# A change to a kernel

A Trainium2 kernel in raw Bass for eight cores. Each change is traced through the code before it is run; then its result is given, and at the end why.

## The inputs

From the reference program:

~~~python
kernel_name = 'mk_seq_postln_d1_jaxref_1024_4a6212'
def setup_inputs(seed: int = 0):
    np.random.seed(seed)
    _w = jnp.asarray
    def _L0_attn_setup():
        import jax, jax.numpy as jnp
        import numpy as np
        import math
        D_MODEL = 1024
        EMB = 1024
        key = jax.random.key(seed)
        ks = jax.random.split(key, 9)
        s = 1.0 / math.sqrt(EMB)
        x = jax.random.normal(ks[0], (4, 2048, EMB), dtype=jnp.float32)
        W1 = jax.random.uniform(ks[1], (EMB, EMB), minval=-s, maxval=s)
        b1 = jax.random.uniform(ks[2], (EMB,), minval=-s, maxval=s)
        W2 = jax.random.uniform(ks[3], (EMB, EMB), minval=-s, maxval=s)
        b2 = jax.random.uniform(ks[4], (EMB,), minval=-s, maxval=s)
        W3 = jax.random.uniform(ks[5], (EMB, EMB), minval=-s, maxval=s)
        b3 = jax.random.uniform(ks[6], (EMB,), minval=-s, maxval=s)
        W4 = jax.random.uniform(ks[7], (EMB, EMB), minval=-s, maxval=s)
        b4 = jax.random.uniform(ks[8], (EMB,), minval=-s, maxval=s)
        return {'x': x, 'W1': W1, 'b1': b1, 'W2': W2, 'b2': b2, 'W3': W3, 'b3': b3, 'W4': W4, 'b4': b4}
    _L0_attn_in = _L0_attn_setup()
    def _L0_ffn_setup():
        import jax, jax.numpy as jnp
        import numpy as np
        EPS = 1e-08
        key = jax.random.key(seed)
        kx, kw = jax.random.split(key)
        x = jax.random.normal(kx, (8, 4096, 1024), dtype=jnp.float32)
        weight = jax.random.normal(kw, (1024, 1024), dtype=jnp.float32) * (1.0 / np.sqrt(1024))
        return {'x': x, 'weight': weight}
    _L0_ffn_in = _L0_ffn_setup()
    _d = {
        "L0_attn_x": _L0_attn_in["x"],
        "L0_attn_W1": _L0_attn_in["W1"],
        "L0_attn_b1": _L0_attn_in["b1"],
        "L0_attn_W2": _L0_attn_in["W2"],
        "L0_attn_b2": _L0_attn_in["b2"],
        "L0_attn_W3": _L0_attn_in["W3"],
        "L0_attn_b3": _L0_attn_in["b3"],
        "L0_attn_W4": _L0_attn_in["W4"],
        "L0_attn_b4": _L0_attn_in["b4"],
        "L0_ffn_weight": _L0_ffn_in["weight"],
    }
    _x0 = _d["L0_attn_x"]
    _d["L0_attn_x"] = jax.random.normal(jax.random.fold_in(jax.random.key(seed), 1), (16, 4096, 1024), dtype=_x0.dtype)
    del _x0
    return _d
~~~

## The kernel

This version passes the check below. Parts that the changes do not touch are left out, as marked.

~~~python
import numpy as np
import ml_dtypes
from contextlib import ExitStack
import concourse.bass as bass
import concourse.mybir as mybir
from concourse.bass_utils import run_bass_kernel_spmd
from concourse.alu_op_type import AluOpType
F32 = mybir.dt.float32
BF16 = mybir.dt.bfloat16
FP8 = mybir.dt.float8e4
AX = mybir.AxisListType.X
AF = mybir.ActivationFunctionType
ADD, SUB, MUL = AluOpType.add, AluOpType.subtract, AluOpType.mult
MAXO, MINO = AluOpType.max, AluOpType.min
C1 = float(3 << 22)
NEG_BIG = -3.0e38
INV32 = 0.03125
INV127 = float(np.float32(1.0) / np.float32(127.0))
INVN = float(np.float32(1.0) / np.float32(1048576.0))
EPS_LN = 1e-5
EPS_Q = 1e-8
# ... lines 22 to 28 stand in the diff
    def ext(name, shape, dt=F32):
        return nc.dram_tensor(name, shape, dt, kind="ExternalInput").ap()
    def scratch(name, shape, dt):
        return nc.dram_tensor(name, shape, dt, kind="Internal").ap()
    xt = ext("xt", [B * S, D])
    xf = ext("xf", [B * D, S])
    w1t, w2t, w3t, w4 = (ext("w1t", [D, D]), ext("w2t", [D, D]),
                         ext("w3t", [D, D]), ext("w4", [D, D]))
    wt = ext("wt", [D, D])
    b1h, b2h, b3h = ext("b1h", [128, 8]), ext("b2h", [128, 8]), ext("b3h", [128, 8])
    b4h = ext("b4h", [128, D])
    out = nc.dram_tensor("out", [B * S, D], F32, kind="ExternalOutput").ap()
    qts = scratch("qts", [B * 8 * 128, S], BF16)
    abh = scratch("abh", [128, 8 * D], BF16)
    wvh = scratch("wvh", [128, 8 * D], BF16)
    ctx = ExitStack()
    with ctx:
        def sem(name):
            return ctx.enter_context(nc.semaphore(name))
        def sems(name, n):
            return [sem("%s%d" % (name, i)) for i in range(n)]
        def sb(name, shape, dt=F32, c=ctx):
            return c.enter_context(nc.sbuf_tensor(name, shape, dt))
        const_ld, b4_ld = sem("const_ld"), sem("b4_ld")
# ... lines 53 to 59 stand in the diff
        qt_ld, res_ld = sems("qt_ld", 2), sems("res_ld", 2)
        pt_ld, aqt_ld = sems("pt_ld", 4), sem("aqt_ld")
        o_st = sems("o_st", 2)
        fold_mm, foldv_mm = sem("fold_mm"), sem("foldv_mm")
        bias_mm, wmean_mm = sem("bias_mm"), sem("wmean_mm")
        p_mm, s_mm, pv_mm, ffn_mm = sem("p_mm"), sem("s_mm"), sem("pv_mm"), sem("ffn_mm")
        v_step = sem("v_step")
        vecs_dv, c_dv, bo_dv = sem("vecs_dv"), sem("c_dv"), sem("bo_dv")
        fodd_ev = sem("fodd_ev")
        wrow_dv, wq_dv = sem("wrow_dv"), sem("wq_dv")
        v_ev, s_ev, negm_dv = sem("v_ev"), sem("s_ev"), sem("negm_dv")
        bn1_dv, nmr_dv, aq_dv = sem("bn1_dv"), sem("nmr_dv"), sem("aq_dv")
        o_ev, f_ev, bn2_dv, out_dv = (sem("o_ev"), sem("f_ev"), sem("bn2_dv"),
                                      sem("out_dv"))
# ... lines 74 to 79 stand in the diff
        fold_ev, foldv_ev, u_ac, wabs_ac = (sem("fold_ev"), sem("foldv_ev"),
                                            sem("u_ac"), sem("wabs_ac"))
# ... lines 82 to 96 stand in the diff
        dotb = sb("dotb", [128, 1])
        epsln = sb("epsln", [128, 1])
        wscv, rws = sb("wscv", [128, 1]), sb("rws", [128, 1])
# ... lines 100 to 107 stand in the diff
            AS = sb("AS", [128, 12, TBW], BF16, c1)
            Wv = sb("Wv", [128, 8, D], BF16, c1)
            bob = sb("bob", [128, D], F32, c1)
        with ExitStack() as c2:
            scor = sb("scor", [128, S], F32, c2)
            Pb = sb("Pb", [128, S], BF16, c2)
            PT = sb("PT", [128, NST, 128], BF16, c2)
            attn = sb("attn", [128, D], F32, c2)
            x1b = [sb("x1_%d" % i, [128, D], F32, c2) for i in range(2)]
        ps = ctx.enter_context(nc.psum_tensor("ps", [128, 8, TBW], F32))
        QTr = [VP[:, 4 * r:4 * r + 4, :].rearrange("p a (z t) -> p (a z) t", z=2)
               for r in range(4)]
        XS = [[Wv[:, 2 * i:2 * i + 2, :].rearrange("p a (z t) -> p (a z) t", z=2)
               for i in range(4)],
              [VP[:, 16 + 2 * i:18 + 2 * i, :].rearrange("p a (z t) -> p (a z) t", z=2)
               for i in range(4)]]
        S1, S2, S4, S3 = (AS[:, 0:4, :], AS[:, 4:8, :], AS[:, 8:12, :], A[:, 0:4, TBW:D])
        p1b = [r2b[0][:, 0:TBW], r2b[0][:, TBW:D]]
# ... lines 126 to 131 stand in the diff
        b2rep = aqT
        b3rep = aqb[:].rearrange("p (c m) -> p c m", c=8)
        def tensor(e):
            for p in range(4):
                e.wait_ge(w12_ld[p], 32)
                for eb in range(8):
                    for c in (2 * p, 2 * p + 1):
                        mm = e.matmul(ps[:, eb, :], w1s[:, c, eb * 128:(eb + 1) * 128],
                                      w2s[:, c, 0:TBW], start=(c == 0), stop=(c == 7),
                                      skip_group_check=True)
                    if p == 3:
                        mm.then_inc(fold_mm, 1)
            for p in range(4):
                e.wait_ge(w2b_ld[p], 16)
                for eb in range(8):
# ... lines 147 to 150 left out
                    for c in (2 * p, 2 * p + 1):
                        mm = e.matmul(ps[:, eb, :], w1s[:, c, eb * 128:(eb + 1) * 128],
                                      w2s[:, c, TBW:D], start=(c == 0), stop=(c == 7),
                                      skip_group_check=True)
# ... lines 155 to 192 left out
            def proj_q7(b, g):
# ... lines 194 to 201 left out
                def product(bank, left, right, start, stop):
                    for c in range(4):
                        mm = e.matmul(ps[:, bank, :], left(c), right(c),
                                      start=(start and c == 0), stop=(stop and c == 3),
                                      skip_group_check=True)
                    mm.then_inc(w_mm, 1)
# ... lines 208 to 240 left out
                e.wait_ge(t_dv, 5 * P + 4)
                for i in range(2):
                    if g > 0:
                        e.wait_ge(w_dv, 10 * (G - 1) + 9 + i)
                    elif i == 0:
                        e.wait_ge(q_ev, NQP * (b + 1) - 1)
                    product(BKC[i], lambda c: S1[:, c, mc[i]], lambda c: T1[:, c, :],
                            True, False)
                e.wait_ge(t_dv, 5 * P + 5)
                for i in range(2):
                    e.wait_ge(w_dv, 10 * G + 3 + i)
                    product(BKB[i], lambda c: A[:, 4 + c, md[i]], lambda c: T4[:, c, :],
                            False, True)
                for i in range(2):
                    e.wait_ge(w_dv, 10 * G + 5 + i)
                    product(BKC[i], lambda c: S4[:, c, mc[i]],
                            lambda c: xT[:, 4 + c, c1], False, True)
# ... lines 258 to 265 stand in the diff
                            e.wait_ge(w_dv, 10 * NWG * (b + 1) - 3)
                        elif j == 2:
                            e.wait_ge(w_dv, 10 * NWG * (b + 1) - 1)
                        elif j == 3:
                            e.wait_ge(w_dv, 10 * NWG * (b + 1) - 2)
                        else:
                            e.wait_ge(v_ev, n - 3)
                        t0 = k * TBW + t4 * 128
                        for c in range(8):
                            mm = e.matmul(ps[:, n % 4, :], xT[:, c, t0:t0 + 128],
# ... lines 276 to 287 stand in the diff
                    mm = e.matmul(ps[:, j % 4, :], qtt[:, i % 2, c, :],
                                  xT[:, c, j * TBW:(j + 1) * TBW],
                                  start=(c == 0), stop=(c == 7))
                mm.then_inc(s_mm, 1)
            def ffn(F):
                e.wait_ge(aqt_ld, 16 * (F + 1))
                if F == 0:
                    e.wait_ge(wq_dv, 8)
                else:
                    e.wait_ge(f_ev, F)
                for h in range(2):
                    for c in range(8):
                        mm = e.matmul(ps[:, 6 + h, :], aqT[:, c, :],
                                      wqT[:, c, h * TBW:(h + 1) * TBW],
                                      start=(c == 0), stop=(c == 7))
                    mm.then_inc(ffn_mm, 1)
            def attend(E_):
                if E_ > 0:
                    e.wait_ge(o_ev, E_ * 2)
                for h in range(2):
                    for q in range(4):
                        if h == 0:
                            e.wait_ge(pt_ld[q], 16 * (E_ + 1))
                        for c in range(q * 8, q * 8 + 8):
                            mm = e.matmul(ps[:, 4 + h, :], PT[:, c, :],
# ... lines 313 to 340 left out
            for b in range(B):
# ... lines 342 to 346 left out
                if b == 0:
                    e.wait_ge(w3_ld, 16)
                    e.wait_ge(w4_ld, 16)
                    for n in range(16):
                        if n == 0:
                            e.wait_ge(w_ac, 4 * NWG)
                        elif n == 1:
                            e.wait_ge(w_dv, 10 * NWG)
                        elif n >= 4:
                            e.wait_ge(foldv_ev, n - 3)
                        eb, h = n // 2, n % 2
                        for c in range(8):
                            mm = e.matmul(ps[:, 4 + n % 4, :],
                                          w3s[:, c, eb * 128:(eb + 1) * 128],
                                          w4s[:, c, h * TBW:(h + 1) * TBW],
                                          start=(c == 0), stop=(c == 7))
                        mm.then_inc(foldv_mm, 1)
                    for h in range(2):
                        e.wait_ge(foldv_ev, 13 + h)
                        for c in range(8):
                            mm = e.matmul(ps[:, 4 + h, :], b3rep[:, c, :],
                                          w4s[:, c, h * TBW:(h + 1) * TBW],
                                          start=(c == 0), stop=(c == 7))
                        mm.then_inc(bias_mm, 1)
# ... lines 371 to 382 stand in the diff
                        scores(b, it, j)
                    if it >= 3:
                        ffn(T0 + it - 3)
# ... lines 386 to 389 left out
                if b + 1 == B:
# ... lines 391 to 401 left out
        def vector(e):
            steps = [0]
            def step(ins):
                steps[0] += 1
                ins.then_inc(v_step, 1)
# ... lines 407 to 473 left out
            def q_out7(b, g):
# ... lines 475 to 513 left out
                e.wait_ge(q_st[u1], 16 * (K1 // 4))
                for i in range(2):
                    e.wait_ge(w_mm, 14 * G + 13 + i)
                    e.wait_ge(w_dv, 10 * G + 1 + i)
                    e.scalar_tensor_tensor(out=QTr[(k0 + 1) % 4][:, ms[i], :],
                                           in0=ps[:, BKC[i], :],
                                           scalar=cb[:, ms[i]:ms[i] + 1], op0=ADD,
                                           in1=r6b[i], op1=ADD).then_inc(w_dv, 1)
            def q_out(k):
                for fb in range(8):
# ... lines 524 to 528 left out
                        a_sums(0, fb // 2 - 1)
                    if k == 1 and fb >= 4:
                        x_sums(0, 0, fb - 4)
                    e.wait_ge(p_mm, n + 1)
# ... lines 533 to 560 stand in the diff
                return stats[:, n:n + w]
            def scores_out(T, jp):
                if jp == 0 and T > 0:
                    e.wait_ge(exp_ac, T)
                e.wait_ge(s_mm, T * 8 + jp * 2 + 2)
                e.tensor_scalar(
                    out=scor[:, jp * 1024:(jp + 1) * 1024],
                    in0=ps[:, (jp * 2) % 4:(jp * 2) % 4 + 2, :],
                    scalar1=1.0, scalar2=NEG_BIG, op0=MUL, op1=MAXO,
                    accum_out=col(64 * (T % 2) + jp)).then_inc(s_ev, 1)
# ... lines 571 to 580 stand in the diff
                s2 = 64 * (Q % 2)
                e.wait_ge(v_step, bn1_at[Q])
                e.bn_aggr(out=col(s2 + 24, 2), in_=col(s2 + 12, 12)).then_inc(bn1_dv, 1)
                e.wait_ge(rstd1_ac, Q + 1)
                step(e.tensor_reduce(out=col(s2 + 58), in_=col(s2 + 54, 2),
                                     axis=AX, op=MAXO))
                step(e.tensor_reduce(out=col(s2 + 59), in_=col(s2 + 56, 2),
                                     axis=AX, op=MINO))
                e.wait_ge(v_step, steps[0])
                step(e.tensor_scalar(out=col(s2 + 60, 2), in0=col(s2 + 58, 2),
                                     scalar1=col(s2 + 24), scalar2=None, op0=SUB))
                e.wait_ge(v_step, steps[0])
                step(e.tensor_reduce(out=col(s2 + 62), in_=col(s2 + 60, 2),
                                     axis=AX, op=MAXO, apply_absolute_value=True))
                e.wait_ge(v_step, steps[0])
# ... lines 596 to 598 left out
                e.wait_ge(v_step, steps[0])
# ... lines 600 to 653 left out
            def norm2(F):
# ... lines 655 to 658 left out
                e.wait_ge(v_step, steps[0])
                e.bn_aggr(out=col(s3 + 48, 2), in_=col(s3 + 36, 12)).then_inc(bn2_dv, 1)
                e.wait_ge(rstd2_ac, F + 1)
                step(e.scalar_tensor_tensor(out=col(s3 + 53), in0=col(s3 + 48),
                                            scalar=-1.0, op0=MUL,
                                            in1=col(s3 + 52), op1=MUL))
                e.wait_ge(v_step, steps[0])
                e.tensor_scalar(out=x1f[:], in0=x1f[:], scalar1=col(s3 + 52),
                                scalar2=col(s3 + 53), op0=MUL,
                                op1=ADD).then_inc(out_dv, 1)
            def attn_out(E_, after_q):
                s1 = 64 * (E_ % 2)
# ... lines 671 to 676 stand in the diff
                    hs = slice(h * TBW, (h + 1) * TBW)
                    e.wait_ge(pv_mm, E_ * 8 + h * 4 + 4)
                    e.scalar_tensor_tensor(out=attn[:, hs], in0=ps[:, 4 + h, :],
                                           scalar=col(s1 + 11), op0=MUL,
                                           in1=r2b[E_ % 2][:, hs],
                                           op1=ADD).then_inc(o_ev, 1)
                    e.wait_ge(o_ev, E_ * 2 + h + 1)
                    step(e.tensor_reduce(out=col(s1 + 54 + h), in_=attn[:, hs],
                                         axis=AX, op=MAXO))
                    step(e.tensor_reduce(out=col(s1 + 56 + h), in_=attn[:, hs],
                                         axis=AX, op=MINO))
                    step(e.bn_stats(out=col(s1 + 12 + 6 * h, 6), in_=attn[:, hs]))
                bn1_at[E_] = steps[0]
            def last_quant():
                Q = B * NST - 1
                s2 = 64 * (Q % 2)
                e.wait_ge(v_step, nmq_at[Q])
# ... lines 694 to 749 left out
            for b in range(B):
# ... lines 751 to 757 left out
                if b > 0:
                    for which in range(4):
                        x_sums(b, 0, which)
                a_sums(b, 3)
                for g in range(NWG):
                    q_out7(b, g)
                if b == 0:
                    e.wait_ge(b4_ld, 16)
                    for h in range(2):
                        e.wait_ge(bias_mm, 4 + h)
                        hs = slice(h * TBW, (h + 1) * TBW)
# ... lines 769 to 790 stand in the diff
                    scores_out(T, 0)
                    scores_out(T, 1)
                    row_term(T)
# ... lines 794 to 829 left out
        def scalar(e):
            steps = [0]
            def step(ins):
                steps[0] += 1
                ins.then_inc(a_step, 1)
            for n in range(0, 16, 2):
                e.wait_ge(fold_mm, n + 1)
                h, eb = n // 8, n % 8
                e.activation(out=A[:, eb, h * TBW:(h + 1) * TBW], in_=ps[:, eb, :],
                             func=AF.Identity, bias=0.0, scale=1.0).then_inc(fold_ev, 1)
            for h in range(2):
                e.wait_ge(bias_mm, 2 + h)
                e.activation(out=ub[:, h * TBW:(h + 1) * TBW], in_=ps[:, 5 + h, :],
                             func=AF.Identity, bias=0.0, scale=1.0).then_inc(u_ac, 1)
            def q_out7(b, g):
                G, k0 = b * NWG + g, 2 + 2 * (g // 2)
                K0 = b * NTB + k0
                for i in range(2):
                    e.wait_ge(w_mm, 14 * G + 1 + i)
                    if G > 0:
                        e.wait_ge(w_dv, 10 * (G - 1) + 7 + i)
                    e.activation(out=p1b[i], in_=ps[:, BKA[i], :], func=AF.Identity,
                                 bias=0.0, scale=1.0).then_inc(w_ac, 1)
                e.wait_ge(q_st[(k0 % 4) * 2], 16 * (K0 // 4))
                for i in range(2):
                    m = 2 * (g % 2) + i
                    e.wait_ge(w_mm, 14 * G + 5 + i)
# ... lines 857 to 876 stand in the diff
                s2 = 64 * (Q % 2)
                e.wait_ge(bn1_dv, Q + 1)
                step(e.activation(out=col(s2 + 27), in_=col(s2 + 25), func=AF.Ln,
                                  bias=epsln[:], scale=1.0))
                e.wait_ge(a_step, steps[0])
                e.activation(out=col(s2 + 28), in_=col(s2 + 27), func=AF.Exp,
                             bias=0.0, scale=-0.5).then_inc(rstd1_ac, 1)
# ... lines 884 to 887 left out
                e.activation(out=x1b[Q % 2][:], in_=attn[:], func=AF.Identity,
                             scale=col(s2 + 28), bias=col(s2 + 29)).then_inc(x1_ac, 1)
            def expo(T):
                s0 = 64 * (T % 2)
# ... lines 892 to 895 left out
                e.activation(out=Pb[:], in_=scor[:], func=AF.Exp, scale=INV32,
                             bias=col(s0 + 9), accum_out=col(s0 + 10)).then_inc(exp_ac, 1)
# ... lines 898 to 914 left out
            def last_tiles():
# ... lines 916 to 926 left out
                e.activation(out=x1L, in_=attn[:], func=AF.Identity,
                             scale=col(s2 + 28), bias=col(s2 + 29)).then_inc(x1_ac, 1)
                norm2(L - 2)
                norm2(L - 1)
                for F in (L - 2, L - 1):
# ... lines 932 to 934 left out
                    e.activation(out=x1f[:], in_=x1f[:], func=AF.Identity,
                                 scale=col(s3 + 52),
                                 bias=col(s3 + 53)).then_inc(o62_ac, 1)
                e.wait_ge(bn2_dv, L + 1)
                step(e.activation(out=col(s2 + 14), in_=col(s2 + 13), func=AF.Ln,
                                  bias=epsln[:], scale=1.0))
                e.wait_ge(a_step, steps[0])
                e.activation(out=col(s2 + 15), in_=col(s2 + 14), func=AF.Exp,
                             bias=0.0, scale=-0.5).then_inc(rstd2_ac, 1)
                e.wait_ge(rstd2_ac, L + 1)
                e.wait_ge(out_dv, L + 1)
                e.activation(out=x1L[:, TBW:D], in_=x1L[:, TBW:D], func=AF.Identity,
                             scale=col(s2 + 15), bias=col(s2 + 16)).then_inc(o62_ac, 1)
                e.wait_ge(o62_ac, 3)
# ... lines 949 to 954 stand in the diff
                        norm1(T0 + it - 2)
                    expo(T0 + it)
                    if it >= 3:
                        norm2(T0 + it - 3)
                norm1(T0 + 30)
                if b + 1 == B:
                    last_tiles()
                    break
                if b + 1 < B:
                    for q in range(4):
                        e.wait_ge(pt_ld[q], 16 * (T0 + NST))
# ... lines 966 to 980 left out
        def gpsimd(e):
# ... lines 982 to 987 left out
            for p in range(4):
                lo, hi = 2 * p, 2 * p + 2
                e.dma_start(out=w1s[:, lo:hi, :],
                            in_=rows(w1t, lo, hi)).then_inc(w12_ld[p], 16)
                e.dma_start(out=w2s[:, lo:hi, 0:TBW],
                            in_=rows(w2t, lo, hi)[:, :, 0:TBW]).then_inc(w12_ld[p], 16)
            for p in range(4):
                lo, hi = 2 * p, 2 * p + 2
                e.dma_start(out=w2s[:, lo:hi, TBW:D],
                            in_=rows(w2t, lo, hi)[:, :, TBW:D]).then_inc(w2b_ld[p], 16)
            for k in range(NTB):
# ... lines 999 to 1004 stand in the diff
                for i in range(NST):
                    T = b * NST + i
                    if T >= 2:
                        e.wait_ge(s_mm, (T - 1) * 8)
                    e.dma_start(out=qtt[:, i % 2],
                                in_=qts[b * 1024:(b + 1) * 1024,
# ... lines 1011 to 1025 stand in the diff
                        elif k == 4:
                            e.wait_ge(aqt_ld, 16 * (b + 1) * NST)
                        elif k == 6:
                            e.wait_ge(w_mm, 14 * (b + 1) * NWG + 4)
# ... lines 1030 to 1032 left out
        def sync(e):
# ... lines 1034 to 1037 left out
            e.dma_start(out=abh, in_=A[:].rearrange("p c o -> p (c o)")).then_inc(a_st, 16)
            e.dma_start(out=bob[:], in_=b4h).then_inc(b4_ld, 16)
            def q_store(b, k):
                for h in range(2):
                    e.wait_ge(q_ev, b * NQP + k * 8 + h * 4 + 4)
                    e.dma_start(out=qts[b * 1024 + h * 512:b * 1024 + (h + 1) * 512,
# ... lines 1044 to 1046 left out
                                ).then_inc(q_st[(k % 4) * 2 + h], 16)
            def q_half(b, k, h):
                e.dma_start(out=qts[b * 1024 + h * 512:b * 1024 + (h + 1) * 512,
# ... lines 1050 to 1052 left out
                            ).then_inc(q_st[(k % 4) * 2 + h], 16)
            def q_store7(b, pi):
                G, k0 = b * NWG + 2 * pi + 1, 2 + 2 * pi
                e.wait_ge(w_ac, 4 * G + 4)
                q_half(b, k0, 0)
                e.wait_ge(w_dv, 10 * G + 6)
                q_half(b, k0 + 1, 1)
                e.wait_ge(w_dv, 10 * G + 8)
# ... lines 1061 to 1066 stand in the diff
                    e.wait_ge(ffn_mm, Q * 2)
                e.dma_start_transpose(out=aqT[:], in_=aqb[:]).then_inc(aqt_ld, 16)
            def out_store(F):
# ... lines 1070 to 1096 left out
                e.dma_start(out=out[L * 128:(L + 1) * 128, 0:TBW],
                            in_=x1L[:, 0:TBW]).then_inc(o_st[L % 2], 16)
            for b in range(B):
# ... lines 1100 to 1125 stand in the diff
                    if it >= 2:
                        aq_turn(T0 + it - 2)
                    if it >= 3:
                        out_store(T0 + it - 3)
                    p_turn(T0 + it)
                if b + 1 == B:
# ... lines 1132 to 1140 left out
                if b + 1 < B:
                    q_store(b + 1, 1)
                    e.wait_ge(pv_mm, (T0 + NST) * 8)
                    e.wait_ge(aq_dv, T0 + NST)
# ... lines 1145 to 1198 left out
    return np.concatenate(outs, axis=0)
~~~

## The check

Each version is built for the chip and then run in the instruction-level simulator with its race detector on. The run must end, and the outputs must be finite and agree with the reference within bounds. A version can fail by a data race, a semaphore race, a deadlock, NaN or inf, wrong values, a read of memory that it has not written, or a refusal by the build. The simulator fills memory that was never written with NaN and refuses most reads of bytes that still belong to an earlier tile.

## Change 1, to the kernel above

~~~diff
--- before.py
+++ after.py
@@ -22,7 +22,7 @@
 B, S, D = 2, 4096, 1024
 NTB, TBW = 8, 512
 NST = 32
-NPG = 80
+NPG = 32
 NQP, NWG = 16, 6
 def build_nc():
     nc = bass.Bass("TRN2", target_bir_lowering=False)
@@ -53,7 +53,7 @@
         w12_ld, w2b_ld = sems("w12_ld", 4), sems("w2b_ld", 4)
         w3_ld, w4_ld = sem("w3_ld"), sem("w4_ld")
         x_ld = sems("x_ld", 8)
-        wt_ld = sems("wt_ld", 2)
+        wt_ld, wt2_ld = sems("wt_ld", 2), sems("wt2_ld", 2)
         a_st, wv_st = sem("a_st"), sem("wv_st")
         a_ld, wv_ld = sem("a_ld"), sem("wv_ld")
         q_st = sems("q_st", 8)
@@ -74,6 +74,9 @@
         q_ev = sem("q_ev")
         w_mm, w_ac, w_dv = sem("w_mm"), sem("w_ac"), sem("w_dv")
         as_dv, t_dv = sem("as_dv"), sem("t_dv")
+        y_mm, y_ac, y_dv = sem("y_mm"), sem("y_ac"), sem("y_dv")
+        ws_dv, xs_dv = sem("ws_dv"), sem("xs_dv")
+        rt_dv, res_po = sem("rt_dv"), sem("res_po")
         aqh_dv, aqh_ld = sem("aqh_dv"), sems("aqh_ld", 2)
         o62_ac, last_st = sem("o62_ac"), sem("last_st")
         a_step = sem("a_step")
@@ -82,15 +85,19 @@
         rstd1_ac, x1_ac, exp_ac, rstd2_ac = (sem("rstd1_ac"), sem("x1_ac"),
                                              sem("exp_ac"), sem("rstd2_ac"))
         xT = sb("xT", [128, 8, S], BF16)
+        with ExitStack() as cw:
+            wsa = sb("wsa", [128, 2, D], F32, cw)
         wqT = sb("wqT", [128, 8, D], FP8)
         ub = sb("ub", [128, D])
         with ExitStack() as cq:
             r67b = sb("r67b", [128, D], F32, cq)
         qtt = sb("qtt", [128, 2, 8, 128], BF16)
         r2b = [sb("r2b%d" % i, [128, D]) for i in range(2)]
+        with ExitStack() as cv:
+            r67v = sb("r67v", [128, D], F32, cv)
         aqb = sb("aqb", [128, D], BF16)
+        junk = sb("junk", [128, D], BF16)
         aqT = sb("aqT", [128, 8, 128], BF16)
-        junk = sb("junk", [128, D], BF16)
         b1f, b2f, b3f = sb("b1f", [128, 8]), sb("b2f", [128, 8]), sb("b3f", [128, 8])
         b1b = sb("b1b", [128, 8], BF16)
         cb = sb("cb", [128, 8])
@@ -100,8 +107,11 @@
         onesf = sb("onesf", [128, 128])
         stats = sb("stats", [128, 128])
         with ExitStack() as c0:
-            w1s, w2s, w3s, w4s = (sb("w%ds" % i, [128, 8, D], BF16, c0)
-                                  for i in range(1, 5))
+            w1s, w2s, w3s = (sb("w%ds" % i, [128, 8, D], BF16, c0)
+                             for i in range(1, 4))
+            with ExitStack() as c00:
+                w4s = sb("w4s", [128, 8, D], BF16, c00)
+            wst = sb("wst", [128, 2, D], F32, c0)
         VP = sb("VP", [128, NST, D], BF16)
         with ExitStack() as c1:
             A = sb("A", [128, 8, D], BF16, c1)
@@ -126,6 +136,11 @@
         r6b = [r2b[1][:, 0:TBW], r2b[1][:, TBW:D]]
         r67 = [r67b[:, 0:TBW], r67b[:, TBW:D]]
         BKA, BKB, BKC = (0, 4), (1, 3), (2, 5)
+        VS1, VS2, VS3, VS4 = [A[:, 2 * i:2 * i + 2, :].rearrange(
+            "p a (z t) -> p (a z) t", z=2) for i in range(4)]
+        VT1, VT2, VT4, VT3 = (AS[:, 0:4, :], AS[:, 4:8, :], AS[:, 8:12, :],
+                              Wv[:, 0:4, TBW:D])
+        r67y = [r67v[:, 0:TBW], r67v[:, TBW:D]]
         aqT62, aqT63 = (Pb[:, 1024:2048].rearrange("p (c m) -> p c m", c=8),
                         Pb[:, 0:1024].rearrange("p (c m) -> p c m", c=8))
         x1L, qL = scor[:, 0:D], scor[:, D:2 * D]
@@ -258,8 +273,8 @@
             def proj_v(b, k):
                 for t4 in range(4):
                     for h in range(2):
-                        n = b * 64 + k * 8 + t4 * 2 + h
-                        j = n - b * 64
+                        j = k * 8 + t4 * 2 + h
+                        n = b * 16 + j
                         if j == 0:
                             e.wait_ge(w_ac, 4 * NWG * (b + 1))
                         elif j == 1:
@@ -276,12 +291,73 @@
                                           Wv[:, c, h * TBW:(h + 1) * TBW],
                                           start=(c == 0), stop=(c == 7))
                         mm.then_inc(p_mm, 1)
+            def proj_v7(b, g):
+                G, P, k0 = b * NWG + g, b * 3 + g // 2, 2 + 2 * (g // 2)
+                t4s = (2 * (g % 2), 2 * (g % 2) + 1)
+                m0 = [slice(k0 * TBW + t * 128, k0 * TBW + t * 128 + 128) for t in t4s]
+                m1 = [slice((k0 + 1) * TBW + t * 128, (k0 + 1) * TBW + t * 128 + 128)
+                      for t in t4s]
+                ms = [slice(t * 128, t * 128 + 128) for t in t4s]
+                def product(bank, left, right, start, stop):
+                    for c in range(4):
+                        mm = e.matmul(ps[:, bank, :], left(c), right(c),
+                                      start=(start and c == 0), stop=(stop and c == 3),
+                                      skip_group_check=True)
+                    mm.then_inc(y_mm, 1)
+                for i in range(2):
+                    if g > 0:
+                        e.wait_ge(y_ac, 4 * (G - 1) + 3 + i)
+                    elif i == 0:
+                        e.wait_ge(v_ev, 16 * (b + 1) - 3)
+                    elif b == 0:
+                        e.wait_ge(bo_dv, 2)
+                    else:
+                        e.wait_ge(w_dv, 10 * NWG * (b + 1))
+                    product(BKA[i], lambda c: xT[:, c, m0[i]], lambda c: Wv[:, c, 0:TBW],
+                            True, False)
+                e.wait_ge(ws_dv, 4 * b + 2)
+                e.wait_ge(xs_dv, 5 * P + 2)
+                for i in range(2):
+                    if g > 0:
+                        e.wait_ge(y_dv, 10 * (G - 1) + 7 + i)
+                    else:
+                        e.wait_ge(v_ev, 16 * (b + 1) - 2 + 2 * i)
+                    product(BKB[i], lambda c: VS2[:, c, ms[i]], lambda c: VT2[:, c, :],
+                            True, False)
+                for i in range(2):
+                    e.wait_ge(y_ac, 4 * G + 1 + i)
+                    product(BKA[i], lambda c: xT[:, 4 + c, m0[i]],
+                            lambda c: Wv[:, 4 + c, 0:TBW], False, True)
+                e.wait_ge(ws_dv, 4 * b + 4)
+                e.wait_ge(xs_dv, 5 * P + 3)
+                for i in range(2):
+                    e.wait_ge(y_dv, 10 * G + 1 + i)
+                    product(BKB[i], lambda c: VS3[:, c, ms[i]], lambda c: VT3[:, c, :],
+                            False, False)
+                e.wait_ge(xs_dv, 5 * P + 4)
+                for i in range(2):
+                    if g > 0:
+                        e.wait_ge(y_dv, 10 * (G - 1) + 9 + i)
+                    elif i == 0:
+                        e.wait_ge(v_ev, 16 * (b + 1) - 1)
+                    product(BKC[i], lambda c: VS1[:, c, ms[i]], lambda c: VT1[:, c, :],
+                            True, False)
+                for i in range(2):
+                    e.wait_ge(y_dv, 10 * G + 3 + i)
+                    product(BKB[i], lambda c: xT[:, 4 + c, m1[i]],
+                            lambda c: VT4[:, c, :], False, True)
+                e.wait_ge(xs_dv, 5 * P + 5)
+                for i in range(2):
+                    e.wait_ge(y_dv, 10 * G + 5 + i)
+                    product(BKC[i], lambda c: VS4[:, c, ms[i]],
+                            lambda c: Wv[:, 4 + c, TBW:D], False, True)
             def scores(b, i, j):
                 T = b * NST + i
                 if j == 0:
                     e.wait_ge(qt_ld[i % 2], 16 * (T // 2 + 1))
                 if i == 0 and j == 0:
-                    e.wait_ge(v_ev, (b + 1) * 64)
+                    e.wait_ge(y_ac, 4 * NWG * (b + 1))
+                    e.wait_ge(y_dv, 10 * NWG * (b + 1))
                 elif i > 0 or j >= 4:
                     e.wait_ge(s_ev, (T * 8 + j - 4) // 2 + 1)
                 for c in range(8):
@@ -371,12 +447,14 @@
                     e.wait_ge(foldv_ev, 16)
                 else:
                     e.wait_ge(wv_ld, 16)
-                for k in range(NTB):
+                for k in range(2):
                     proj_v(b, k)
-                    if b == 0 and k == 2:
+                    if b == 0 and k == 0:
                         e.wait_ge(wrow_dv, 1)
                         e.matmul(ps[:, 6, 0:1], onesf[:], stats[:, 104:105],
                                  start=True, stop=True).then_inc(wmean_mm, 1)
+                for g in range(NWG):
+                    proj_v7(b, g)
                 T0 = b * NST
                 for it in range(NST):
                     for j in range(4):
@@ -533,28 +611,100 @@
                     e.tensor_scalar(out=QTr[k % 4][:, fb, :], in0=ps[:, n % 4, :],
                                     scalar1=cb[:, fb:fb + 1], scalar2=None,
                                     op0=ADD).then_inc(q_ev, 1)
-            def v_out(b, k):
-                if k < 4:
-                    e.wait_ge(q_st[2 * k], 32 * (b + 1))
-                    e.wait_ge(q_st[2 * k + 1], 32 * (b + 1))
-                for t4 in range(4):
-                    for h in range(2):
-                        n = k * 8 + t4 * 2 + h
-                        e.wait_ge(p_mm, b * NPG + NQP + n + 1)
-                        e.tensor_tensor(out=VP[:, k * 4 + t4, h * TBW:(h + 1) * TBW],
-                                        in0=ps[:, n % 4, :],
-                                        in1=bob[:, h * TBW:(h + 1) * TBW],
-                                        op=ADD).then_inc(v_ev, 1)
+            def w_sums(b, which):
+                W11, W12 = Wv[:, 0:4, 0:TBW], Wv[:, 0:4, TBW:D]
+                W21, W22 = Wv[:, 4:8, 0:TBW], Wv[:, 4:8, TBW:D]
+                if which == 0:
+                    if b == 0:
+                        e.wait_ge(foldv_ev, 16)
+                    else:
+                        e.wait_ge(wv_ld, 16)
+                    e.tensor_tensor(out=VT1, in0=W12, in1=W11, op=SUB).then_inc(ws_dv, 1)
+                    e.wait_ge(ws_dv, 4 * b + 1)
+                    e.tensor_tensor(out=VT2, in0=W22, in1=VT1, op=SUB).then_inc(ws_dv, 1)
+                    e.wait_ge(ws_dv, 4 * b + 2)
+                    e.tensor_tensor(out=VT4, in0=W21, in1=VT2, op=SUB).then_inc(ws_dv, 1)
+                else:
+                    e.wait_ge(p_mm, (b + 1) * NPG)
+                    e.wait_ge(wv_st, 16)
+                    e.tensor_tensor(out=VT3, in0=W22, in1=W12, op=SUB).then_inc(ws_dv, 1)
+            def v_sums(b, pi, which):
+                P, k0 = b * 3 + pi, 2 + 2 * pi
+                a0, a1 = (slice(k0 * TBW, (k0 + 1) * TBW),
+                          slice((k0 + 1) * TBW, (k0 + 2) * TBW))
+                X11, X12 = xT[:, 0:4, a0], xT[:, 4:8, a0]
+                X21, X22 = xT[:, 0:4, a1], xT[:, 4:8, a1]
+                last = 14 * (b * NWG + 2 * pi - 1)
+                if which == 0:
+                    if pi > 0:
+                        e.wait_ge(y_mm, last + 4)
+                    e.tensor_tensor(out=VS2, in0=X21, in1=X22, op=ADD).then_inc(xs_dv, 1)
+                    e.wait_ge(xs_dv, 5 * P + 1)
+                    e.tensor_tensor(out=VS2, in0=VS2, in1=X11, op=SUB).then_inc(xs_dv, 1)
+                elif which == 1:
+                    if pi > 0:
+                        e.wait_ge(y_mm, last + 8)
+                    e.tensor_tensor(out=VS3, in0=X11, in1=X21, op=SUB).then_inc(xs_dv, 1)
+                elif which == 2:
+                    if pi > 0:
+                        e.wait_ge(y_mm, last + 10)
+                    e.tensor_tensor(out=VS1, in0=X21, in1=X22, op=ADD).then_inc(xs_dv, 1)
+                else:
+                    if pi > 0:
+                        e.wait_ge(y_mm, last + 14)
+                    e.wait_ge(xs_dv, 5 * P + 2)
+                    e.tensor_tensor(out=VS4, in0=X12, in1=VS2, op=SUB).then_inc(xs_dv, 1)
+            def v_out7(b, g):
+                G, k0 = b * NWG + g, 2 + 2 * (g // 2)
+                more = g % 2 == 1 and g < NWG - 1
+                r0 = [k0 * 4 + 2 * (g % 2), k0 * 4 + 2 * (g % 2) + 1]
+                r1 = [r0[0] + 4, r0[1] + 4]
+                for i in range(2):
+                    e.wait_ge(y_mm, 14 * G + 3 + i)
+                    e.wait_ge(y_ac, 4 * G + 1 + i)
+                    if g > 0:
+                        e.wait_ge(y_dv, 10 * (G - 1) + 9 + i)
+                    e.tensor_tensor(out=r6b[i], in0=ps[:, BKB[i], :], in1=p1b[i],
+                                    op=ADD).then_inc(y_dv, 1)
+                if more:
+                    v_sums(b, g // 2 + 1, 0)
+                for i in range(2):
+                    e.wait_ge(y_mm, 14 * G + 7 + i)
+                    e.tensor_tensor(out=r67y[i], in0=ps[:, BKB[i], :], in1=p1b[i],
+                                    op=ADD).then_inc(y_dv, 1)
+                if more:
+                    v_sums(b, g // 2 + 1, 1)
+                if g == 0:
+                    for r in range(4, 8):
+                        e.wait_ge(q_st[r], 32 * (b + 1))
+                for i in range(2):
+                    e.wait_ge(y_mm, 14 * G + 9 + i)
+                    e.wait_ge(y_dv, 10 * G + 3 + i)
+                    e.tensor_tensor(out=VP[:, r1[i], TBW:D], in0=ps[:, BKC[i], :],
+                                    in1=r67y[i], op=ADD).then_inc(y_dv, 1)
+                if more:
+                    v_sums(b, g // 2 + 1, 2)
+                for i in range(2):
+                    e.wait_ge(y_mm, 14 * G + 11 + i)
+                    e.tensor_tensor(out=VP[:, r1[i], 0:TBW], in0=ps[:, BKB[i], :],
+                                    in1=p1b[i], op=ADD).then_inc(y_dv, 1)
+                for i in range(2):
+                    e.wait_ge(y_mm, 14 * G + 13 + i)
+                    e.wait_ge(y_dv, 10 * G + 1 + i)
+                    e.tensor_tensor(out=VP[:, r0[i], TBW:D], in0=ps[:, BKC[i], :],
+                                    in1=r6b[i], op=ADD).then_inc(y_dv, 1)
+                if more:
+                    v_sums(b, g // 2 + 1, 3)
             def w_quant(c):
-                w = r2b[c % 2]
-                e.wait_ge(wt_ld[c % 2], 16 * (4 + c // 2 + 1))
-                step(e.tensor_scalar(out=w[:], in0=w[:], scalar1=rws[:], scalar2=1.0,
+                w = wst[:, c % 2, :]
+                e.wait_ge(wt2_ld[c % 2], 16 * (c // 2 + 1))
+                step(e.tensor_scalar(out=w, in0=w, scalar1=rws[:], scalar2=1.0,
                                      op0=MUL, op1=MINO))
                 e.wait_ge(v_step, steps[0])
-                step(e.tensor_scalar(out=w[:], in0=w[:], scalar1=-1.0, scalar2=C1,
+                step(e.tensor_scalar(out=w, in0=w, scalar1=-1.0, scalar2=C1,
                                      op0=MAXO, op1=ADD))
                 e.wait_ge(v_step, steps[0])
-                e.tensor_scalar(out=wqT[:, c, :], in0=w[:], scalar1=-C1, scalar2=None,
+                e.tensor_scalar(out=wqT[:, c, :], in0=w, scalar1=-C1, scalar2=None,
                                 op0=ADD, saturate=False).then_inc(wq_dv, 1)
             bn1_at, nmq_at = {}, {}
             def col(n, w=1):
@@ -571,10 +721,10 @@
             def row_term(T):
                 s0 = 64 * (T % 2)
                 e.wait_ge(res_ld[T % 2], 16 * (T // 2 + 1))
-                step(e.scalar_tensor_tensor(
+                e.scalar_tensor_tensor(
                     out=junk[:], in0=r2b[T % 2][:], scalar=1.0, op0=MUL,
-                    in1=ub[:], op1=MUL, accum_out=col(s0 + 5)))
-                e.wait_ge(v_step, steps[0])
+                    in1=ub[:], op1=MUL, accum_out=col(s0 + 5)).then_inc(rt_dv, 1)
+                e.wait_ge(rt_dv, T + 1)
                 step(e.tensor_scalar(out=col(s0 + 4), in0=col(s0 + 5),
                                      scalar1=dotb[:], scalar2=None, op0=ADD))
             def norm1(Q):
@@ -671,6 +821,7 @@
                 e.wait_ge(exp_ac, E_ + 1)
                 step(e.reciprocal(out=col(s1 + 11), in_=col(s1 + 10)))
                 e.wait_ge(v_step, steps[0])
+                e.wait_ge(res_po, E_ + 1)
                 if after_q:
                     e.wait_ge(aq_dv, E_)
                 for h in range(2):
@@ -769,22 +920,29 @@
                         e.tensor_tensor(out=bob[:, hs], in0=ps[:, 4 + h, :],
                                         in1=bob[:, hs], op=ADD).then_inc(bo_dv, 1)
                     e.wait_ge(bo_dv, 2)
-                for k in range(NTB):
-                    v_out(b, k)
-                    if b == 0 and k == 1:
-                        e.wait_ge(wabs_ac, 8)
-                        e.tensor_reduce(out=stats[:, 104:105], in_=stats[:, 96:104],
-                                        axis=AX, op=ADD).then_inc(wrow_dv, 1)
-                    if b == 0 and k == 2:
-                        e.wait_ge(wmean_mm, 1)
-                        step(e.tensor_scalar(out=wscv[:], in0=ps[:, 6, 0:1], scalar1=INVN,
-                                             scalar2=EPS_Q, op0=MUL, op1=ADD))
-                        e.wait_ge(v_step, steps[0])
-                        step(e.reciprocal(out=rws[:], in_=wscv[:]))
-                        e.wait_ge(v_step, steps[0])
-                    if b == 0 and 3 <= k < 7:
-                        w_quant(2 * (k - 3))
-                        w_quant(2 * (k - 3) + 1)
+                w_sums(b, 0)
+                for which in range(4):
+                    v_sums(b, 0, which)
+                if b == 0:
+                    e.wait_ge(wabs_ac, 8)
+                    e.tensor_reduce(out=stats[:, 104:105], in_=stats[:, 96:104],
+                                    axis=AX, op=ADD).then_inc(wrow_dv, 1)
+                    e.wait_ge(wmean_mm, 1)
+                    step(e.tensor_scalar(out=wscv[:], in0=ps[:, 6, 0:1], scalar1=INVN,
+                                         scalar2=EPS_Q, op0=MUL, op1=ADD))
+                    e.wait_ge(v_step, steps[0])
+                    step(e.reciprocal(out=rws[:], in_=wscv[:]))
+                    e.wait_ge(v_step, steps[0])
+                    for c in range(5):
+                        w_quant(c)
+                w_sums(b, 1)
+                for g in range(NWG):
+                    v_out7(b, g)
+                    if b == 0 and g == 0:
+                        w_quant(5)
+                        w_quant(6)
+                    if b == 0 and g == 2:
+                        w_quant(7)
                 T0 = b * NST
                 for it in range(NST):
                     T = T0 + it
@@ -857,20 +1015,53 @@
                     e.activation(out=QTr[k0 % 4][:, m, :], in_=ps[:, BKA[i], :],
                                  func=AF.Identity, bias=cb[:, m:m + 1],
                                  scale=1.0).then_inc(w_ac, 1)
+            def w_abs(c):
+                e.wait_ge(wt_ld[c % 2], 16 * (c // 2 + 1))
+                if c > 0:
+                    e.wait_ge(wabs_ac, c)
+                e.activation(out=junk[:], in_=wsa[:, c % 2, :], func=AF.Abs, bias=0.0,
+                             scale=1.0,
+                             accum_out=stats[:, 96 + c:97 + c]).then_inc(wabs_ac, 1)
+            def v_out(b, k):
+                e.wait_ge(q_st[2 * k], 32 * (b + 1))
+                e.wait_ge(q_st[2 * k + 1], 32 * (b + 1))
+                for t4 in range(4):
+                    for h in range(2):
+                        n = k * 8 + t4 * 2 + h
+                        e.wait_ge(p_mm, b * NPG + NQP + n + 1)
+                        e.activation(out=VP[:, k * 4 + t4, h * TBW:(h + 1) * TBW],
+                                     in_=ps[:, n % 4, :], func=AF.Identity, bias=0.0,
+                                     scale=1.0).then_inc(v_ev, 1)
+            def v_out7(b, g):
+                G, k0 = b * NWG + g, 2 + 2 * (g // 2)
+                for i in range(2):
+                    e.wait_ge(y_mm, 14 * G + 1 + i)
+                    if G > 0:
+                        e.wait_ge(y_dv, 10 * (G - 1) + 7 + i)
+                    e.activation(out=p1b[i], in_=ps[:, BKA[i], :], func=AF.Identity,
+                                 bias=0.0, scale=1.0).then_inc(y_ac, 1)
+                if g == 0:
+                    e.wait_ge(q_st[4], 32 * (b + 1))
+                    e.wait_ge(q_st[5], 32 * (b + 1))
+                if b == 0 and g == 4:
+                    e.wait_ge(wq_dv, 8)
+                for i in range(2):
+                    e.wait_ge(y_mm, 14 * G + 5 + i)
+                    e.activation(out=VP[:, k0 * 4 + 2 * (g % 2) + i, 0:TBW],
+                                 in_=ps[:, BKA[i], :], func=AF.Identity, bias=0.0,
+                                 scale=1.0).then_inc(y_ac, 1)
             for g in range(NWG):
                 q_out7(0, g)
+                if g % 2 == 1:
+                    w_abs(g - 1)
+                    w_abs(g)
             for n in range(16):
                 e.wait_ge(foldv_mm, n + 1)
                 eb, h = n // 2, n % 2
                 e.activation(out=Wv[:, eb, h * TBW:(h + 1) * TBW], in_=ps[:, 4 + n % 4, :],
                              func=AF.Identity, bias=0.0, scale=1.0).then_inc(foldv_ev, 1)
-            for c in range(8):
-                e.wait_ge(wt_ld[c % 2], 16 * (c // 2 + 1))
-                if c > 0:
-                    e.wait_ge(wabs_ac, c)
-                e.activation(out=junk[:], in_=r2b[c % 2][:], func=AF.Abs, bias=0.0,
-                             scale=1.0,
-                             accum_out=stats[:, 96 + c:97 + c]).then_inc(wabs_ac, 1)
+            w_abs(6)
+            w_abs(7)
             def col(n):
                 return stats[:, n:n + 1]
             def norm1(Q):
@@ -949,6 +1140,10 @@
                 e.dma_start(out=out[L * 128:(L + 1) * 128, TBW:D],
                             in_=x1L[:, TBW:D]).then_inc(last_st, 16)
             for b in range(B):
+                for k in range(2):
+                    v_out(b, k)
+                for g in range(NWG):
+                    v_out7(b, g)
                 T0 = b * NST
                 for it in range(NST):
                     if it >= 2:
@@ -999,6 +1194,12 @@
                 x_load(0, k)
             e.dma_start(out=w3s[:], in_=rows(w3t, 0, 8)).then_inc(w3_ld, 16)
             e.dma_start(out=w4s[:], in_=rows(w4, 0, 8)).then_inc(w4_ld, 16)
+            def res_add(T):
+                e.wait_ge(res_ld[T % 2], 16 * (T // 2 + 1))
+                e.wait_ge(rt_dv, T + 1)
+                e.wait_ge(bo_dv, 2)
+                e.tensor_tensor(out=r2b[T % 2][:], in0=r2b[T % 2][:], in1=bob[:],
+                                op=ADD).then_inc(res_po, 1)
             for b in range(B):
                 for r in range(8):
                     e.wait_ge(q_st[r], 32 * (b + 1))
@@ -1011,15 +1212,21 @@
                                         i * 128:(i + 1) * 128].rearrange(
                                             "(c p) t -> p c t", p=128)
                                 ).then_inc(qt_ld[i % 2], 16)
-                    if T == 0:
-                        e.wait_ge(wq_dv, 8)
+                    if i == 0:
+                        e.wait_ge(y_dv, 10 * NWG * (b + 1))
+                    else:
+                        res_add(T - 1)
                     if T >= 2:
                         e.wait_ge(o_ev, (T - 1) * 2)
                     e.dma_start(out=r2b[i % 2][:],
                                 in_=xt[T * 128:(T + 1) * 128, :]
                                 ).then_inc(res_ld[i % 2], 16)
+                if b + 1 == B:
+                    res_add(B * NST - 1)
                 if b + 1 < B:
                     for k in range(NTB):
+                        if k == 2:
+                            res_add((b + 1) * NST - 1)
                         e.wait_ge(s_mm, ((b + 1) * NST - 1) * 8 + k + 1)
                         if k == 2:
                             e.wait_ge(aqt_ld, 16 * ((b + 1) * NST - 1))
@@ -1061,6 +1268,11 @@
                 q_half(b, k0, 1)
                 e.wait_ge(w_dv, 10 * G + 10)
                 q_half(b, k0 + 1, 0)
+            def w_load1(c):
+                if c >= 2:
+                    e.wait_ge(wabs_ac, c - 1)
+                e.dma_start(out=wsa[:, c % 2, :], in_=wt[c * 128:(c + 1) * 128, :]
+                            ).then_inc(wt_ld[c % 2], 16)
             def aq_turn(Q):
                 e.wait_ge(aq_dv, Q + 1)
                 if Q > 0:
@@ -1100,26 +1312,23 @@
                 if b == 0:
                     q_store(0, 0)
                     q_store(0, 1)
+                    w_load1(0)
+                    w_load1(1)
                 for pi in range(3):
                     q_store7(b, pi)
+                    if b == 0:
+                        w_load1(2 * pi + 2)
+                        w_load1(2 * pi + 3)
                 if b == 0:
-                    for c in range(8):
-                        if c >= 2:
-                            e.wait_ge(wabs_ac, c - 1)
-                        e.dma_start(out=r2b[c % 2][:],
-                                    in_=wt[c * 128:(c + 1) * 128, :]
-                                    ).then_inc(wt_ld[c % 2], 16)
                     e.wait_ge(foldv_ev, 16)
                     e.dma_start(out=wvh,
                                 in_=Wv[:].rearrange("p c o -> p (c o)")).then_inc(wv_st, 16)
+                    e.wait_ge(bias_mm, 5)
                     for c in range(8):
                         if c >= 2:
                             e.wait_ge(wq_dv, c - 1)
-                        else:
-                            e.wait_ge(wabs_ac, 7 + c)
-                        e.dma_start(out=r2b[c % 2][:],
-                                    in_=wt[c * 128:(c + 1) * 128, :]
-                                    ).then_inc(wt_ld[c % 2], 16)
+                        e.dma_start(out=wst[:, c % 2, :], in_=wt[c * 128:(c + 1) * 128, :]
+                                    ).then_inc(wt2_ld[c % 2], 16)
                     e.wait_ge(wv_st, 16)
                 T0 = b * NST
                 for it in range(NST):
~~~

### Trace

1. The hunks in order.
 - `NPG` 80 to 32; new semaphores `wt2_ld`, `y_*`, `ws_dv`, `xs_dv`, `rt_dv`, `res_po`.
 - Scoped tensors `wsa` (under `wqT`), `r67v` (under `aqb`, `junk`) and `wst` (under `w4s`); `junk` moves ahead of `aqT`.
 - New views `VS*` in `A`, `VT*` in `AS` and `Wv`, and `r67y`.
 - `proj_v` now runs for k=0,1 only, with `n = b * 16 + j`; `proj_v7` does the rest over banks 0,4 / 1,3 / 2,5. `scores` waits on `y_ac`, `y_dv`; the mean matmul moves to k=0.
 - Vector: `w_sums`, `v_sums`, `v_out7`, `w_quant` on `wst`, `row_term` on `rt_dv`, and `attn_out` waiting on `res_po`.
 - Scalar: `w_abs` on `wsa`, `v_out` without `bob`, `v_out7`. Pool: `res_add`. Sync: `w_load1`, then `wst` loads.

2. Space and aliases.
 - `wsa` is 2·1024·4 = 8 KiB and `wqT` is 8 KiB of fp8.
 - `r67v` is 4 KiB, `aqb`+`junk` 2+2 KiB.
 - `wst` is 8 KiB of `w4s`'s 16. `c0` stays 64 KiB, equal to `VP`, so w1s..w4s are `VP` rows 0-7, 8-15, 16-23, 24-31 and `wst` is rows 24-27.
 - In `c1`, `A` 16 K, `AS` 12 K and `Wv` 16 K put `bob` at 44 K; `c2` is 16+8+8+4+8 = 44 K, so `bob` survives attention. No growth.

3. Is the algebra right? With T1=W12−W11, T2=W22−T1, `VT4`=W21−T2, T3=W22−W12, S2=X21+X22−X11, S3=X11−X21, S1=X21+X22, S4=X12−S2:
 - bank A ends as X11·W11+X12·W21 = V11, and `p1b` holds its first product.
 - `r6b`=p1+p6, `r67y`=p1+p6+p7.
 - V22=`r67y`+S1T1, V21=p1+p6+p7+X22·`VT4`, V12=`r6b`+S1T1+S4W22.
 These are the Winograd forms, and row indices `r0`, `r1=r0+4` match `k0*4` and `(k0+1)*4`. Correct.

4. Counts for one g. `y_mm`: 1-2 p1, 3-4 p6, 5-6 V11, 7-8 p7, 9-10 p5, 11-12 p4, 13-14 p3. `v_out7` waits 3,7,9,11,13 (+i) on Vector and 1,5 on Scalar. `y_dv` has ten per g: 1-2 `r6b`, 3-4 `r67y`, 5-6 V22, 7-8 V21, 9-10 V12. Before reopening a bank PE waits `10 * (G - 1) + 7 + i` for B, `+ 9 + i` for C and `4 * (G - 1) + 3 + i` for A; between products of a bank, `10G+1`, `+3`, `+5`. Each names the last reader.

5. g=0 banks. The last `proj_v` tiles are j=12..15 in banks 0..3. A[0] waits `16(b+1)-3`, i.e. j=12; B waits 14 and 16, i.e. j=13 and 15; C[0] waits 15, i.e. j=14. Banks 4 and 5: in b=0 `bo_dv` 2 follows the bias reads; in b=1 `w_dv` 120 and `w_ac` 48 cover the Q readers. The mean in bank 6 follows `foldv_ev` 16. No PSUM conflict.

6. May Vector overwrite `A` and `AS`? `q_out7` for g=5 waits `w_mm` up to 14G+14, so every Q product has finished. The DMA to `abh` also reads `A`; the body of `a_sums` is left out, but `S3` already lies in `A` and is filled on the same queue before. For pair 1, `last=14`: VS2 after 18, VS3 after 22, VS1 after 24, VS4 after 28, each the second g's reader. `xs_dv` 2,3,4,5 and `ws_dv` 2,4 match their writers. Closed on printed waits, apart from the unseen `abh` wait.

7. `VT3` overwrites W12 inside `Wv`. Its readers are `proj_v` (`p_mm` 32(b+1), with 16+16 tiles per batch), the `wvh` store (`wv_st` 16) and `VT1`, earlier on Vector. `proj_v7` reads only W11, W21, W22. In b=1 `wv_ld` is waited before the reads.

8. Weight staging. Scalar's `w_abs(2)` after g=3 needs `w_load1(2)`, issued after `q_store7(0,0)`, which needs `w_ac` 8 and `w_dv` 20, both from g≤1; `w_load1(3)` needs `wabs_ac` 2, from g=1. The last, `w_load1(7)`, needs 6, from g=5. No cycle. `wqT` is written only after Vector's `wabs_ac` 8. `wst` loads wait `bias_mm` 5, the last `w4s` reader; chunk c waits `wq_dv` c−1. Rows 24-27 are first written at g=4: Scalar waits `wq_dv` 8, and Vector ran `w_quant(7)` after g=2.

9. Could PE stall for ever at `wrow_dv`? Vector needs `foldv_ev` 16, `wabs_ac` 8 and its own sums first; Scalar reaches `w_abs(7)` before any `v_out`. PE then continues. Vector's `w_quant(0..4)` needs only Sync's loads, and Sync waits on nothing PE holds back.

10. `r67v` over `aqb`/`junk`. b=0: `b3rep` has been read by `bias_mm` 5 and Scalar's junk writes precede `wabs_ac` 8, both waited by Vector. b=1: the last transpose of tile 31 reads `aqb`; Pool waits `aqt_ld` 16·32 before x block 4, which Q and hence `y_mm` follow. Later `junk` and `aqb` writes are Vector's own and come after its `s_mm` wait in `scores_out`, for which `scores` first waited all of the batch's `y_dv`. The region is ordered.

11. `VP` writes over `QTr`: `v_out` k=0,1 waits q_st 0-3 at 32(b+1); Scalar's `v_out7` waits 4,5; Vector waits 4-7. `p1b` at b=1, g=0: PE waited `w_dv` 57-59 of that batch, covering Q's reads.

12. `res_add(T)` is fp32 SBUF on Pool, with no PSUM, legal by the Trainium skill's rule that GpSimd cannot touch PSUM. It waits for the load, `row_term`'s raw read (`rt_dv`) and `bo_dv`. `attn_out` waits `res_po` E+1, and reload T+2 waits `o_ev`. Adding `bob` after normalising equals adding it to V, since the weights sum to 1.
 Cycle test: load T needs `res_add(T-1)` (row_term T−1) and attn_out(T−2), whose `res_add(T-2)` came one trip earlier. At T=1, `res_add(0)` needs only load 0. Tile 31's add sits at k=2 ahead of that trip's `aqt_ld` wait; tile 63's follows the loop. Load 0 waits `y_dv` 60, freeing `p1b` and `r6b`. No cycle.

13. `scores` at i=0 waits all `y_ac` and `y_dv`, so V is complete and `A`, `AS`, `Wv` are free for `scor`, `Pb`, `PT`. Hidden lines that use `NPG` or finish the last tile cannot be judged.

14. No fault is found in the printed lines. The riskiest new access is `wst` inside `VP` rows 24-27, closed by `e.wait_ge(wq_dv, 8)` at g=4 and `e.wait_ge(bias_mm, 5)`. The forecast is a pass, with the remaining doubt in left-out waits.

Verdict before the run: it passes the check (chance of passing: 85 in 100).

### Result

The version passed the check. It also gave the right result on a Trainium2 chip.

## Why change 1 passed

A near version failed with a semaphore race:

~~~text
SemaphoreRace: SP (I-21219) increments semaphore 120:wt_ld0 from 64 to 80 and is not ordered after Activation (I-19121)'s wait for it >= 64, which can be met by SP (I-21213) (incremented it to 64) and also by this update: on hardware the wait may pass after either.
~~~

From that version to this one:

~~~diff
--- before.py
+++ after.py
@@ -54,5 +54,5 @@
         w3_ld, w4_ld = sem("w3_ld"), sem("w4_ld")
         x_ld = sems("x_ld", 8)
-        wt_ld = sems("wt_ld", 2)
+        wt_ld, wt2_ld = sems("wt_ld", 2), sems("wt2_ld", 2)
         a_st, wv_st = sem("a_st"), sem("wv_st")
         a_ld, wv_ld = sem("a_ld"), sem("wv_ld")
@@ -698,5 +698,5 @@
             def w_quant(c):
                 w = wst[:, c % 2, :]
-                e.wait_ge(wt_ld[c % 2], 16 * (4 + c // 2 + 1))
+                e.wait_ge(wt2_ld[c % 2], 16 * (c // 2 + 1))
                 step(e.tensor_scalar(out=w, in0=w, scalar1=rws[:], scalar2=1.0,
                                      op0=MUL, op1=MINO))
@@ -1329,5 +1329,5 @@
                             e.wait_ge(wq_dv, c - 1)
                         e.dma_start(out=wst[:, c % 2, :], in_=wt[c * 128:(c + 1) * 128, :]
-                                    ).then_inc(wt_ld[c % 2], 16)
+                                    ).then_inc(wt2_ld[c % 2], 16)
                     e.wait_ge(wv_st, 16)
                 T0 = b * NST
~~~

The weakest place is the second pass over the weights. Before the change both passes counted on `wt_ld`. That was ordered, because the second pass's first two loads waited `e.wait_ge(wabs_ac, 7 + c)`, so Scalar's Abs passes over chunks 6 and 7 had finished. The change gives that pass its own buffer, `wst`, and drops that wait; after chunk 7's load, whose own wait is `wabs_ac` 6 (the end of `w_abs(5)`), Sync now waits only `foldv_ev` 16 and `bias_mm` 5 before the first `wst` load. On Scalar, `foldv_ev` 16 comes just before `w_abs(6)`, so nothing orders the load after that wait, or after the end of chunk 6's load, which that wait counts.

In the near version the load still raised `wt_ld[0]`. First-pass chunks 0, 2, 4, 6 take it to 16, 32, 48, 64; `w_abs(6)` waits 64; the `wst` load of chunk 0 raises it from 64 to 80. These are the message's values, so its Activation wait is `w_abs(6)` and its two SP instructions are, by count, chunk 6 and that load.

The rule behind the message: a later increment that can also meet a wait must be ordered after it, or after the increments that the wait counted. The Trainium skill's DMA page gives the chip side: two DMAs in flight on one semaphore can fill a count before the earlier one has landed. No chip run of the near version is shown.

`wt2_ld` removes the sharing: `w_quant` waits `16 * (c // 2 + 1)` there, and each later load of a slot follows `wq_dv`.

The trace in hindsight. The forecast was right. Step 8 came closest: it ordered the `wst` bytes through `bias_mm` 5 and `wq_dv`, and its counts recompute correctly. It never asked whether the dropped `wabs_ac` wait had also protected the shared semaphore, nor what `wt2_ld` is for; step 1 merely lists the name.

One step is false. Step 12: "`res_add(0)` needs only load 0"; it also waits `rt_dv` at 1 and `bo_dv` at 2. No cycle follows, as `row_term(0)` needs nothing later than trip 0's loads.

Step 6 rested on the left-out `abh` wait, and step 13 left hidden `NPG` users and last-tile lines open. The pass shows no failure in the simulator there; the chip gave the right result.

To carry over. When a DMA stream moves to a new buffer and its wait on the old buffer's readers is dropped, check whether that wait also kept its increments after earlier waits on a semaphore the two streams share.
